# A change to a kernel

A Trainium2 kernel in raw Bass. Each change is traced through the code before it is run; then its result is given, and at the end why.

## The inputs

From the reference program:

~~~python
kernel_name = 'mk_macaron_d1_jaxref_r8_0dc3fc'
~~~

The reference program's inputs, by name, type and shape:

~~~text
L0_attn_hidden_states: float32 [16, 256, 128]
L0_attn_Wq: float32 [128, 128]
L0_attn_Wk: float32 [128, 128]
L0_attn_Wv: float32 [128, 128]
L0_attn_Wo: float32 [128, 128]
L0_ffn_gate_w: float32 [8, 128]
L0_ffn_expert_bias: float32 [8]
L0_ffn_w1: float32 [8, 128, 352]
L0_ffn_w2: float32 [8, 352, 128]
L0_ffn_w3: float32 [8, 128, 352]
~~~

## The kernel

This version passes the check below. Parts that the changes do not touch are left out, as marked.

~~~python
from contextlib import ExitStack
import concourse.bass as bass
import numpy as np
from concourse import mybir
P = 128
BATCH, SEQ, D = 16, 256, 128
HEADS, HD = 16, 8
PAIRS = HEADS // 2
EXPERTS, HIDDEN, TOP_K = 8, 352, 2
TILES = BATCH * SEQ // P
HALVES = 2
TH = TILES // HALVES
NB = BATCH // HALVES
NT = TOP_K * TH + EXPERTS - 1
HC = -(-HIDDEN // P)
HP = HC * P
LN_EPS = 1e-5
FAR = 1e30
SIDE = PAIRS * (NB + 1 - 3)
LOOPS = False
RG = TH // 4
RING = 4
NTERM = 7
STACK = 2 * HD * NTERM
F32, BF16, I32 = mybir.dt.float32, mybir.dt.bfloat16, mybir.dt.int32
ALU, ACT, AX = mybir.AluOpType, mybir.ActivationFunctionType, mybir.AxisListType
C_ID, C_BEFORE, C_ONES = 0, P, 2 * P
C_REV = 3 * P
C_STEP = C_REV + EXPERTS
C_TILE = C_STEP + TH
C_SEG = C_TILE + NT
C_END = C_SEG + EXPERTS * TH
def constants():
    c = np.zeros((P, C_END), np.float32)
    c[:, C_ID:C_ID + P] = np.eye(P)
    c[:, C_BEFORE:C_BEFORE + P] = np.triu(np.ones((P, P)), 1)
    c[:, C_ONES:C_ONES + P] = 1
    c[:, C_REV:C_STEP] = EXPERTS - np.arange(EXPERTS)
    c[:, C_STEP:C_TILE] = P * np.arange(TH)
    c[:, C_TILE:C_SEG] = np.arange(NT)
    c[:, C_SEG:] = np.tile(np.arange(TH) > 0, EXPERTS)
    return c
def wait(eng, sem, value):
    if not isinstance(value, int) or value > 0:
        eng.wait_ge(sem, value)
def steps(eng, first, last, low, high, body, unroll=2):
    high = low + (high - low) // unroll * unroll
    for i in range(first, low):
        body(i, i % unroll, i // unroll)
    if LOOPS:
        with eng.Fori(low // unroll, high // unroll) as j:
            for r in range(unroll):
                body(unroll * j + r, r, j)
    else:
        high = low
    for i in range(high, last):
        body(i, i % unroll, i // unroll)
def advance(side, ticks, i):
    for _ in range(ticks(i)):
        next(side, None)
def at(view, i):
    return view[:, bass.ds(i, 1)]
def one(view, i):
    return at(view, i).squeeze(1)
def build(nc, x, wq, wk, wv, wo, gate, bias, w1, w2, w3, consts, out):
    with ExitStack() as ctx:
        def sb(name, shape, dt=F32):
            return ctx.enter_context(nc.sbuf_tensor(name, shape, dt))
        def sem(name):
            return ctx.enter_context(nc.semaphore(name))
        X = sb("X", [P, TILES, D])
        CT = sb("CT", [P, C_END])
# ... lines 73 to 75 left out
        GATE = sb("GATE", [P, EXPERTS])
        BIAS = sb("BIAS", [P, EXPERTS])
# ... lines 78 to 81 left out
        amean, arstd = sb("amean", [P, TILES]), sb("arstd", [P, TILES])
# ... lines 83 to 106 left out
        xeT = sb("xeT", [P, 2, P])
        act1 = sb("act1", [P, 2, HIDDEN])
        hid = sb("hid", [P, 2, HP])
        hidT = sb("hidT", [P, 2, HP])
        ye = sb("ye", [P, RING, D])
        zeros = sb("zeros", [P, NT * 32])
        slots_in = [nc.dram_tensor(f"slots_in{h}", [NT * P, D], F32).ap() for h in range(HALVES)]
        slots_out = [nc.dram_tensor(f"slots_out{h}", [NT * P, D], F32).ap() for h in range(HALVES)]
        WQ, WK, WV, WO = (sb(n, [P, D]) for n in ("WQ", "WK", "WV", "WO"))
        identb = sb("identb", [P, P], BF16)
        xa, xaT = sb("xa", [P, 2, D]), sb("xaT", [P, SEQ])
        split = sb("split", [P, 2, 3, SEQ], BF16)
        resid = sb("resid", [P, 2, SEQ])
        QS = [sb(f"QS{q}", [P, PAIRS, 2, SEQ], BF16) for q in range(2)]
        KS = [sb(f"KS{q}", [P, PAIRS, SEQ], BF16) for q in range(2)]
        zrows = sb("zrows", [2, 4 * 2 * SEQ], BF16)
        V1 = [sb(f"V1_{q}", [P, 2, HEADS, 32]) for q in range(3)]
        PT = sb("PT", [P, 4, 2, SEQ])
        mx = sb("mx", [P, 2, PAIRS, 2])
        nm = sb("nm", [P, 2, 4 * PAIRS], BF16)
        nmT = sb("nmT", [4 * PAIRS, SEQ], BF16)
        oT = sb("oT", [P, HEADS // 4, SEQ])
        rsum, on = sb("rsum", [P, 2, HEADS]), sb("on", [P, 2, D])
        onT = sb("onT", [P, SEQ])
        scratch = nc.dram_tensor("stacks", [2, 2, 2, PAIRS, HD, NTERM, SEQ], BF16).ap()
        banks = ctx.enter_context(nc.psum_tensor("banks", [P, 8, 512], F32))
        PS = [banks[:, b, :] for b in range(8)]
        s_x = [sem(f"s_x{h}") for h in range(HALVES)]
        s_const = sem("s_const")
        s_w = sem("s_w")
        s_cleared = [sem(f"s_cleared{h}") for h in range(HALVES)]
        s_zero = sem("s_zero")
        s_dve = sem("s_dve")
        s_var, s_pow = sem("s_var"), sem("s_pow")
        s_xr, s_rt, s_rte, s_lg = sem("s_xr"), sem("s_rt"), sem("s_rte"), sem("s_lg")
        s_shift, s_exp = sem("s_shift"), sem("s_exp")
        s_rowsum, s_count = sem("s_rowsum"), sem("s_count")
        s_slot, s_rows, s_expert, s_lgread = sem("s_slot"), sem("s_rows"), sem("s_expert"), sem("s_lgread")
        s_scat = [sem(f"s_scat{h}") for h in range(HALVES)]
        s_xe = [sem(f"s_xe{r}") for r in range(RING)]
        s_xt, s_xte, s_u1, s_u3 = sem("s_xt"), sem("s_xte"), sem("s_u1"), sem("s_u3")
        s_act, s_hid, s_ht, s_hte = sem("s_act"), sem("s_hid"), sem("s_ht"), sem("s_hte")
        s_y, s_ye = sem("s_y"), sem("s_ye")
        s_st = [sem(f"s_st{r}") for r in range(RING)]
        GC = 4
        s_gath = [[sem(f"s_gath{h}_{c}") for c in range(GC)] for h in range(HALVES)]
        s_comb = sem("s_comb")
        s_out = sem("s_out")
        s_xa, s_at, s_ate, s_qk, s_v, s_ve = (sem(n) for n in ("s_xa", "s_at", "s_ate", "s_qk", "s_v", "s_ve"))
        s_hi, s_res, s_mid, s_lo, s_wr = (sem(n) for n in ("s_hi", "s_res", "s_mid", "s_lo", "s_wr"))
        s_stack = [[sem(f"s_stack{q}_{c}") for c in range(2)] for q in range(2)]
        s_mrow = [sem(f"s_mrow{q}") for q in range(2)]
        s_s, s_max, s_nm, s_nmt, s_nmte = (sem(n) for n in ("s_s", "s_max", "s_nm", "s_nmt", "s_nmte"))
        s_sc, s_exp2, s_av, s_ove = (sem(n) for n in ("s_sc", "s_exp2", "s_av", "s_ove"))
        s_ot, s_on, s_ont, s_onte, s_proj, s_add = (sem(n) for n in ("s_ot", "s_on", "s_ont", "s_onte",
                                                                     "s_proj", "s_add"))
        s_wa, s_vzero = sem("s_wa"), sem("s_vzero")
        chain = [0]
        def link(eng, ins):
            chain[0] += 1
            ins.then_inc(s_dve, 1)
            eng.wait_ge(s_dve, chain[0])
        block = ctx.enter_context(nc.Block())
        def norm_stats(eng, tiles, mean):
            for t in range(0, TH, 4):
                for i in range(t, t + 4):
# ... lines 173 to 185 left out
        def norm_root(eng, n, rstd):
            yield
            eng.wait_ge(s_pow, n + 1)
            link(eng, eng.tensor_tensor(rr[:], rough[:], rough[:], ALU.mult))
            link(eng, eng.scalar_tensor_tensor(rr[:], rr[:], -0.5, var[:], ALU.mult, ALU.mult))
            link(eng, eng.scalar_tensor_tensor(rstd, rr[:], 1.5, rough[:], ALU.add, ALU.mult))
            yield
        def norm_of_attention(eng, h, n):
            tiles = slice(h * TH, (h + 1) * TH)
            yield from norm_stats(eng, X[:, tiles, :], amean[:, tiles])
            yield from norm_root(eng, n, arstd[:, tiles])
        def route_vector(eng, g, n, h):
# ... lines 198 to 216 left out
            eng.wait_ge(s_lgread, (RG + 1) * g + RG)
            over_e = lambda a: a.unsqueeze(2).to_broadcast([P, TH, EXPERTS])
            over_t = lambda a: a.unsqueeze(1).to_broadcast([P, TH, EXPERTS])
            rev = over_t(CT[:, C_REV:C_STEP])
            link(eng, eng.tensor_reduce(colmax[:], logits[:], AX.X, ALU.max))
# ... lines 222 to 254 left out
            yield
            flat = lambda a: a[:].rearrange("p e t -> p (e t)")
            link(eng, eng.tensor_tensor_scan(flat(upto), CT[:, C_SEG:C_END], flat(taken), 0.0,
                                             ALU.mult, ALU.add))
            link(eng, eng.tensor_tensor(place[:], upto[:], taken[:], ALU.subtract))
# ... lines 260 to 262 left out
            et = [P, EXPERTS, TH]
            link(eng, eng.tensor_tensor(over[:], counts.unsqueeze(2).to_broadcast(et),
                                        CT[:, C_STEP:C_TILE].unsqueeze(1).to_broadcast(et), ALU.is_gt))
            link(eng, eng.tensor_reduce(tiles_of[:], over[:], AX.X, ALU.add))
            yield
# ... lines 268 to 272 left out
            yield
            link(eng, eng.tensor_tensor(place[:], place[:], start[:, :].unsqueeze(2).to_broadcast(et), ALU.add))
            for k in range(TOP_K):
                link(eng, eng.tensor_tensor(picked[:, k], chosen[:, k],
# ... lines 277 to 287 left out
            ne = [P, NT, EXPERTS]
            link(eng, eng.tensor_tensor(passed[:], CT[:, C_TILE:C_SEG].unsqueeze(2).to_broadcast(ne),
                                        last_tile[:, :].unsqueeze(1).to_broadcast(ne), ALU.is_ge))
            yield
            link(eng, eng.tensor_reduce(expert_f[:], passed[:], AX.X, ALU.add))
            link(eng, eng.tensor_scalar(expert_f[:], expert_f[:], float(EXPERTS - 1), None, ALU.min))
            eng.tensor_copy(expert[h][:], expert_f[:]).then_inc(s_expert, 1)
            yield
        def route_tensor(eng, g):
            for _ in range(9):
                yield
            for k in range(RG):
                eng.wait_ge(s_xr, TH * g + 4 * k + 4)
                wait(eng, s_lgread, (RG + 1) * g + k)
                for i in range(4):
                    last = eng.transpose(PS[7][:, i * P:(i + 1) * P], xr[:, i, :], ident)
                last.then_inc(s_rt, 1)
                yield
                yield
                eng.wait_ge(s_rte, RG * g + k + 1)
                for i in range(4):
                    last = eng.matmul(PS[7][:, i * EXPERTS:(i + 1) * EXPERTS], xrT[:, i, :], GATE[:],
                                      start=True, stop=True)
                last.then_inc(s_lg, 1)
                yield
                yield
            for _ in range(12):
                yield
            eng.wait_ge(s_rowsum, g + 1)
            eng.matmul(PS[7][:, 0:EXPERTS], CT[:, C_BEFORE:C_BEFORE + P], rowsum[:], start=True, stop=True)
            eng.matmul(PS[7][:, EXPERTS:2 * EXPERTS], ones, rowsum[:], start=True, stop=True)\
               .then_inc(s_count, 1)
            yield
        def route_scalar(eng, g):
            for _ in range(10):
                yield
            for k in range(RG):
                eng.wait_ge(s_rt, RG * g + k + 1)
                wait(eng, s_lg, RG * g + k)
                eng.copy(xrT[:].rearrange("p t n -> p (t n)"), PS[7]).then_inc(s_rte, 1)
                for _ in range(4):
                    yield
            eng.wait_ge(s_shift, g + 1)
            eng.activation(weight[:], shifted[:], ACT.Exp).then_inc(s_exp, 1)
            yield
        def root_gpsimd(eng, n):
            eng.wait_ge(s_var, n + 1)
            eng.tensor_tensor(rough[:], var[:], half_power[:], ALU.pow).then_inc(s_pow, 1)
        def scatter_gpsimd(eng, g, h):
            if g < HALVES:
                eng.wait_ge(s_cleared[h], 16)
            eng.wait_ge(s_slot, g + 1)
            for k in range(TOP_K):
                for t in range(TH):
                    if t % 4 == 0:
                        eng.wait_ge(s_rows, (TOP_K * g + k) * TH + t + 4)
                    eng.indirect_dma_start(slots_in[h], bass.IndirectOffsetOnAxis(ap=slot[h][:, k, t:t + 1], axis=0),
                                           rows[h][:, k, t, :], None).then_inc(s_scat[h], 16)
        def gather_gpsimd(eng, g, h):
            for r in range(RING):
                eng.wait_ge(s_st[r], 16 * stored(g + 1, r))
            per = TH // GC
            for c in range(GC):
                for t in range(c * per, (c + 1) * per):
                    for k in range(TOP_K):
                        eng.indirect_dma_start(rows[h][:, k, t, :], None, slots_out[h],
                                               bass.IndirectOffsetOnAxis(ap=slot[h][:, k, t:t + 1], axis=0))\
                           .then_inc(s_gath[h][c], 16)
        def combine_vector(eng, g, h):
            per = TH // GC
            for c in range(GC):
                eng.wait_ge(s_gath[h][c], 16 * TOP_K * per * (g // HALVES + 1))
                a, b = (rows[h][:, k, c * per:(c + 1) * per, :] for k in range(TOP_K))
                xc = X[:, h * TH + c * per:h * TH + (c + 1) * per, :]
                link(eng, eng.tensor_tensor(a, a, b, ALU.add))
                yield
                eng.scalar_tensor_tensor(xc, a, 0.5, xc, ALU.mult, ALU.add).then_inc(s_comb, 1)
                yield
            eng.wait_ge(s_comb, GC * (g + 1))
        def stored(g, r):
            return g * len(range(r, NT, RING))
        def expert_sync(eng, g, h):
            b = g * NT
            eng.wait_ge(s_scat[h], 16 * TOP_K * TH * (g // HALVES + 1))
            lag = RING + 2
            def body(i, r, j):
                fixed = isinstance(i, int)
                if not fixed or i < NT:
                    wait(eng, s_xt, b + i - RING + 1)
                    eng.dma_start(xe[:, r, :], slots_in[h][bass.ds(i * P, P), :]).then_inc(s_xe[r], 16)
                if not fixed or i >= lag:
                    eng.wait_ge(s_ye, b + i - lag + 1)
                    q = (r - lag) % RING
                    eng.dma_start(slots_out[h][bass.ds((i - lag) * P, P), :], ye[:, q, :]).then_inc(s_st[q], 16)
            steps(eng, 0, NT + lag, 2 * RING, NT, body, RING)
        def expert_tensor(eng, g, h, side, ticks):
            b = g * NT
            def number(i):
                return eng.value_load(expert[h][0:1, bass.ds(i, 1)], min_val=0, max_val=EXPERTS - 1)
            def turn(i, r, j):
                eng.wait_ge(s_xe[r], 16 * (stored(g, r) + 1 + j))
                wait(eng, s_xte, b + i)
                eng.transpose(PS[0][:, 0:P], xe[:, r, :], ident).then_inc(s_xt, 1)
            def up(i, r):
                e = number(i)
                eng.wait_ge(s_xte, b + i + 1)
                wait(eng, s_act, b + i - 1)
                eng.matmul(PS[2 + r][:, 0:HIDDEN], xeT[:, r, :], one(W1[:, :, :], e), start=True, stop=True)\
                   .then_inc(s_u1, 1)
                wait(eng, s_hid, b + i - 1)
                eng.matmul(PS[4 + r][:, 0:HIDDEN], xeT[:, r, :], one(W3[:, :, :], e), start=True, stop=True)\
                   .then_inc(s_u3, 1)
            def down(i, r):
                e = number(i)
                eng.wait_ge(s_hte, b + i + 1)
                wait(eng, s_ye, b + i)
                for c in range(HC):
                    last = eng.matmul(PS[1][:, 0:D], hidT[:, r, c * P:(c + 1) * P], one(W2[:, :, c, :], e),
                                      start=c == 0, stop=c == HC - 1)
                last.then_inc(s_y, 1)
            def turn_hidden(i, r):
                eng.wait_ge(s_hid, b + i + 1)
                wait(eng, s_hte, b + i)
                for c in range(HC):
                    last = eng.transpose(PS[6][:, c * P:(c + 1) * P], hid[:, r, c * P:(c + 1) * P], ident)
                last.then_inc(s_ht, 1)
            def body(i, r, j):
                fixed = isinstance(i, int)
                if not fixed or -1 <= i < NT - 1:
                    turn(i + 1, (r + 1) % RING, j + (r + 1) // RING)
                if not fixed or 0 <= i < NT:
                    up(i, r % 2)
                if not fixed or 2 <= i:
                    down(i - 2, r % 2)
                if not fixed or 1 <= i <= NT:
                    turn_hidden(i - 1, 1 - r % 2)
                advance(side, ticks, i)
            if g == 0:
                eng.wait_ge(s_w, 16 * (3 + EXPERTS))
            eng.wait_ge(s_expert, g + 1)
            steps(eng, -1, NT + 2, RING, NT - 1, body, RING)
        def expert_scalar(eng, g, side, ticks):
            b = g * NT
            def body(i, r, j):
                fixed = isinstance(i, int)
                if not fixed or -1 <= i < NT - 1:
                    eng.wait_ge(s_xt, b + i + 2)
# ... lines 435 to 447 left out
        def expert_vector(eng, g, side, ticks):
            b = g * NT
            def body(i, r, j):
                fixed = isinstance(i, int)
                if not fixed or i < NT:
                    eng.wait_ge(s_act, b + i + 1)
                    eng.wait_ge(s_u3, b + i + 1)
                    wait(eng, s_ht, b + i - 1)
                    eng.tensor_tensor(hid[:, r % 2, 0:HIDDEN], PS[4 + r % 2][:, 0:HIDDEN], act1[:, r % 2, :], ALU.mult)\
                       .then_inc(s_hid, 1)
                if not fixed or i >= 1:
                    eng.wait_ge(s_ht, b + i)
                    wait(eng, s_y, b + i - 2)
                    eng.tensor_copy(hidT[:, 1 - r % 2, :], PS[6][:, 0:HP]).then_inc(s_hte, 1)
                advance(side, ticks, i)
            steps(eng, 0, NT + 1, RING, NT - 1, body, RING)
        FILLS = ((2, 5), (5, 8), (8, 10), (10, 13), (13, 16), (), (), (0, 2))
        scale = float(HD) ** -0.5
        def fills(n, u):
            m = n + 1 + u // (PAIRS - 1)
            return [(m, f, f // 2, f % 2) for f in range(*FILLS[u])] if FILLS[u] and 0 <= m < BATCH else []
        def attention_tensor(eng, side, ticks):
            for n in range(-2, BATCH + 1):
                ahead, nxt, now, done = (0 <= n + 2 < BATCH, 0 <= n + 1 < BATCH, 0 <= n < BATCH, 0 <= n - 1 < BATCH)
                for u in range(PAIRS):
                    fill = maxima_scores(eng, fills(n, u))
                    next(fill, None)
                    if now:
                        q = n % 2
                        if u == 0:
                            eng.wait_ge(s_mrow[q], 32 * (n // 2 + 1))
                        for kt in range(2):
                            f = 2 * (PAIRS * n + u) + kt
                            wait(eng, s_exp2, f - 2)
                            eng.matmul(PS[f % 3], KS[q][:, u, kt * P:(kt + 1) * P],
                                       QS[q][:, u, :, :].rearrange("p e n -> p (e n)"),
                                       start=True, stop=True).then_inc(s_sc, 1)
                    next(fill, None)
                    if now and u > 0:
                        values(eng, n, u - 1)
                    next(fill, None)
                    if ahead and u == 0:
                        m = n + 2
                        eng.wait_ge(s_xa, 2 * (m + 1))
                        wait(eng, s_ve, m)
                        wait(eng, s_nmte, n + 1)
                        wait(eng, s_add, n - 1)
                        for i in range(2):
                            last = eng.transpose(PS[6][:, i * P:(i + 1) * P], xa[:, i, :], ident)
                        last.then_inc(s_at, 1)
                    if ahead and u == 1:
                        eng.wait_ge(s_ate, n + 3)
                        for part, w in enumerate((WQ, WK)):
                            last = eng.matmul(PS[6][:, part * SEQ:(part + 1) * SEQ], w[:], xaT[:],
                                              start=True, stop=True)
                        last.then_inc(s_qk, 1)
                    if ahead and u == 2:
                        eng.wait_ge(s_res, n + 3)
                        for kt in range(2):
                            last = eng.matmul(PS[6][:, kt * P:(kt + 1) * P], xaT[:, kt * P:(kt + 1) * P], WV[:],
                                              start=True, stop=True)
                        last.then_inc(s_v, 1)
                    if done and u in (3, 4):
                        qt = u - 3
                        eng.wait_ge(s_ove, 2 * n)
                        if u == 3:
                            eng.wait_ge(s_ve, min(n + 3, BATCH))
                            eng.wait_ge(s_nmte, min(n + 1, BATCH))
                            wait(eng, s_add, n - 1)
                        else:
                            eng.wait_ge(s_on, 2 * n - 1)
                        for c in range(HEADS // 4):
                            last = eng.transpose(PS[6][:, c * P:(c + 1) * P], oT[:, c, qt * P:(qt + 1) * P], ident)
                        last.then_inc(s_ot, 1)
                    if done and u == 6:
                        eng.wait_ge(s_on, 2 * n)
                        if nxt:
                            eng.wait_ge(s_nmte, n + 2)
                        for qt in range(2):
                            last = eng.transpose(PS[6][:, qt * P:(qt + 1) * P], on[:, qt, :], ident)
                        last.then_inc(s_ont, 1)
                    if nxt and u == 5:
                        eng.wait_ge(s_nm, n + 2)
                        if done:
                            eng.wait_ge(s_on, 2 * n)
                        elif ahead:
                            eng.wait_ge(s_ve, n + 3)
                        for qt in range(2):
                            last = eng.transpose(PS[6][0:4 * PAIRS, :].bitcast(BF16)[:, qt * P:(qt + 1) * P],
                                                 nm[:, qt, :], identb[:])
                        last.then_inc(s_nmt, 1)
                    if done and u == 7:
                        eng.wait_ge(s_onte, n)
                        for qt in range(2):
                            last = eng.matmul(PS[6][:, qt * P:(qt + 1) * P], onT[:, qt * P:(qt + 1) * P], WO[:],
                                              start=True, stop=True)
                        last.then_inc(s_proj, 1)
                    if now and u == PAIRS - 1:
                        values(eng, n, u)
                    advance(side, ticks, PAIRS * n + u)
        def maxima_scores(eng, todo):
            for m, f, pair, qt in todo:
                q = m % 2
                if f % 8 == 0:
                    eng.wait_ge(s_stack[q][f // 8], 80 * (m // 2 + 1))
                wait(eng, s_max, 2 * PAIRS * m + f - 1)
                for e in range(2):
                    last = eng.matmul(PS[3 + f % 2][:, e * SEQ:(e + 1) * SEQ],
                                      QS[q][:, pair, e, qt * P:(qt + 1) * P], KS[q][:, pair, :],
                                      start=True, stop=True)
                last.then_inc(s_s, 1)
                yield
        def values(eng, n, u):
            eng.wait_ge(s_exp2, 2 * (PAIRS * n + u + 1))
            if u == 0:
                eng.wait_ge(s_ve, n + 1)
            if u % 4 == 0:
                wait(eng, s_ove, 2 * n + u // 4)
            for e in range(2):
                j = (2 * u + e) % 4
                for kt in range(2):
                    last = eng.matmul(PS[5][32 * j:32 * j + 32, (u // 2 % 2) * SEQ:(u // 2 % 2 + 1) * SEQ],
                                      V1[n % 3][:, kt, 2 * u + e, :], PT[:, 2 * (u % 2) + kt, e, :],
                                      start=kt == 0, stop=kt == 1, tile_position=(0, 32 * j))
            last.then_inc(s_av, 1)
        def attention_scalar(eng, side, ticks):
            for n in range(-2, BATCH + 1):
                ahead, nxt, now, done = (0 <= n + 2 < BATCH, 0 <= n + 1 < BATCH, 0 <= n < BATCH, 0 <= n - 1 < BATCH)
                for u in range(PAIRS):
                    if now:
                        wait(eng, s_av, PAIRS * n + u - 1)
                        for kt in range(2):
                            f = 2 * (PAIRS * n + u) + kt
                            eng.wait_ge(s_sc, f + 1)
                            eng.activation(PT[:, f % 4].rearrange("p e n -> p (e n)"), PS[f % 3], ACT.Exp,
                                           scale=scale).then_inc(s_exp2, 1)
                    if u == 0 and done:
                        read_values(eng, n - 1, 1)
                    if u == 4 and now:
                        read_values(eng, n, 0)
                    if u == 0 and ahead:
                        eng.wait_ge(s_at, n + 3)
                        wait(eng, s_v, n + 2)
                        eng.copy(xaT[:], PS[6][:, 0:SEQ]).then_inc(s_ate, 1)
                    if u == 1 and ahead:
                        eng.wait_ge(s_qk, n + 3)
                        wait(eng, s_wr, 64 * (n + 2))
                        eng.copy(split[:, :, 0, :], PS[6][:, :].rearrange("p (s n) -> p s n", s=2)).then_inc(s_hi, 1)
                    if u == 2 and ahead:
                        eng.wait_ge(s_res, n + 3)
                        eng.copy(split[:, :, 1, :], resid[:, :, :]).then_inc(s_mid, 1)
                        q = (n + 2) % 3
                        eng.wait_ge(s_v, n + 3)
                        wait(eng, s_av, PAIRS * n)
                        eng.copy(V1[q][:, :, :, 0:HD],
                                 PS[6][:, 0:2 * P].rearrange("p (k a d) -> p k a d", k=2, d=HD)).then_inc(s_ve, 1)
                    if u == 6 and done:
                        eng.wait_ge(s_ont, n)
                        wait(eng, s_proj, n - 1)
                        eng.copy(onT[:], PS[6][:, 0:SEQ]).then_inc(s_onte, 1)
                    if u == 5 and nxt:
                        eng.wait_ge(s_nmt, n + 2)
                        if n + 1 > 0:
                            p = n % 2
                            eng.wait_ge(s_mrow[p], 32 * (n // 2 + 1))
                        eng.copy(nmT[:], PS[6][0:4 * PAIRS, :].bitcast(BF16)[:, 0:SEQ]).then_inc(s_nmte, 1)
                    advance(side, ticks, PAIRS * n + u)
        def read_values(eng, n, i):
            eng.wait_ge(s_av, PAIRS * n + 4 * (i + 1))
            wait(eng, s_ot, 2 * n)
            eng.copy(oT[:, 2 * i:2 * i + 2, :].rearrange("p c n -> p (c n)"), PS[5][:, :]).then_inc(s_ove, 1)
        def normed_pair(eng, n):
            wait(eng, s_at, n)
            for i in range(2):
                t = 2 * n + i
                eng.tensor_scalar(xa[:, i, :], X[:, t, :], amean[:, t:t + 1], arstd[:, t:t + 1],
                                  ALU.subtract, ALU.mult).then_inc(s_xa, 1)
        def attention_vector(eng, side, ticks):
            normed_pair(eng, 0)
            for n in range(-2, BATCH + 1):
                ahead, nxt, now, done = (0 <= n + 2 < BATCH, 0 <= n + 1 < BATCH, 0 <= n < BATCH, 0 <= n - 1 < BATCH)
                for u in range(PAIRS):
                    if u == 2 and ahead:
                        eng.wait_ge(s_hi, n + 3)
                        eng.tensor_tensor(resid[:], PS[6][:, :].rearrange("p (s n) -> p s n", s=2),
                                          split[:, :, 0, :], ALU.subtract).then_inc(s_res, 1)
                    for m, f, pair, qt in fills(n, u):
                        eng.wait_ge(s_s, 2 * PAIRS * m + f + 1)
                        if f == 0:
                            wait(eng, s_nm, m)
                        eng.tensor_reduce(mx[:, qt, pair, :], PS[3 + f % 2][:, :].rearrange("p (e n) -> p e n", e=2),
                                          AX.X, ALU.max).then_inc(s_max, 1)
                    if u == 2 and ahead:
                        eng.wait_ge(s_mid, n + 3)
                        eng.tensor_tensor(split[:, :, 2, :], resid[:], split[:, :, 1, :], ALU.subtract).then_inc(s_lo, 1)
                    if u in (3, 4) and done:
                        qt = u - 3
                        eng.wait_ge(s_ot, 2 * n - 1 + qt)
                        sums = PS[6][:, :].rearrange("p (a c) -> p a c", c=32)
                        link(eng, eng.reciprocal(rsum[:, qt, :], sums[:, :, HD]))
                        wait(eng, s_ont, n - 1)
                        eng.tensor_tensor(on[:, qt, :].rearrange("p (a d) -> p a d", d=HD), sums[:, :, 0:HD],
                                          rsum[:, qt, :].unsqueeze(2).to_broadcast([P, HEADS, HD]),
                                          ALU.mult).then_inc(s_on, 1)
                    if u == 4 and nxt:
                        eng.wait_ge(s_max, 2 * PAIRS * (n + 2))
                        wait(eng, s_nmt, n + 1)
                        m4 = mx[:].rearrange("p q r e -> p q (r e)")
                        n4 = nm[:].rearrange("p q (t m) -> p q t m", t=2)
                        link(eng, eng.tensor_scalar(n4[:, :, 0, :], m4, -1.0, None, ALU.mult))
                        eng.scalar_tensor_tensor(n4[:, :, 1, :], m4, -1.0, n4[:, :, 0, :], ALU.mult,
                                                 ALU.subtract).then_inc(s_nm, 1)
                    if u == 6 and 0 <= n + 3 < BATCH:
                        normed_pair(eng, n + 3)
                    if u == 7 and done:
                        eng.wait_ge(s_proj, n)
                        xb = X[:, 2 * n - 2:2 * n, :]
                        eng.tensor_tensor(xb, PS[6][:, 0:SEQ].rearrange("p (q n) -> p q n", q=2), xb,
                                          ALU.add).then_inc(s_add, 1)
                    advance(side, ticks, PAIRS * n + u)
        def attention_sync(eng):
            for n in range(-2, BATCH):
                if n + 2 < BATCH:
                    m, q = n + 2, n % 2
                    eng.wait_ge(s_lo, m + 1)
                    if m >= 2:
                        for c in range(2):
                            eng.wait_ge(s_stack[q][c], 80 * (m // 2))
                    flat = scratch[q].rearrange("s e r d t n -> s (e r d) t n")
                    for s, reps in ((0, 2), (1, 3)):
                        parts = 6 // reps
                        eng.dma_start(flat[s, :, 0:6, :].rearrange("c (a b) n -> c a (b n)", a=reps),
                                      split[:, s, 0:parts, :].rearrange("c b n -> c (b n)").unsqueeze(1)
                                      .to_broadcast([P, reps, parts * SEQ])).then_inc(s_wr, 16)
                    eng.dma_start(flat[0, :, 6, :], split[:, 0, 0, :]).then_inc(s_wr, 16)
                    eng.dma_start(flat[1, :, 6, :], split[:, 1, 2, :]).then_inc(s_wr, 16)
                    eng.wait_ge(s_wr, 64 * (m + 1))
                    stack(eng, n, m, 0)
                if 0 <= n + 1 < BATCH:
                    m, q = n + 1, (n + 1) % 2
                    eng.wait_ge(s_nmte, m + 1)
                    for t in range(2):
                        eng.dma_start(QS[q][STACK + t:STACK + t + 1].rearrange("p r e n -> p (r e) n"),
                                      nmT[2 * PAIRS * t:2 * PAIRS * (t + 1), :]).then_inc(s_mrow[q], 16)
                if n + 2 < BATCH:
                    stack(eng, n, n + 2, 1)
        def stack(eng, n, m, c):
            q = m % 2
            wait(eng, s_sc, 2 * (PAIRS * n + 4 * (c + 1)))
            pairs = slice(4 * c, 4 * c + 4)
            for e in range(2):
                for side, dst in ((0, QS[q][:, pairs, e, :]), (1, KS[q][:, pairs, :])):
                    eng.dma_start(dst[e * STACK // 2:(e + 1) * STACK // 2],
                                  scratch[q, side, e, pairs].rearrange("r d t n -> (d t) r n"))\
                       .then_inc(s_stack[q][c], 16)
            eng.dma_start(QS[q][STACK:STACK + 2, pairs, :, :].rearrange("p r e n -> p (r e n)"), zrows[:])\
               .then_inc(s_stack[q][c], 16)
        @block.sync
        def _(sp):
            xv = x.rearrange("(t p) d -> p t d", p=P)
            sp.dma_start(CT[:], consts).then_inc(s_const, 16)
            sp.dma_start(X[:, 0:TH, :], xv[:, 0:TH, :]).then_inc(s_x[0], 16)
            sp.dma_start(GATE[:], gate).then_inc(s_const, 16)
            sp.dma_start(BIAS[:], bias.partition_broadcast(P)).then_inc(s_const, 16)
            sp.dma_start(X[:, TH:TILES, :], xv[:, TH:TILES, :]).then_inc(s_x[1], 16)
            sp.wait_ge(s_zero, 1)
            for h in range(HALVES):
                sp.dma_start(slots_in[h].rearrange("(p r) d -> p (r d)", p=P).rearrange("p (a n) -> p a n", a=4),
                             zeros[:, :].unsqueeze(1).to_broadcast([P, 4, NT * 32])).then_inc(s_cleared[h], 16)
            sp.dma_start(W1[:], w1.rearrange("e d h -> d e h")).then_inc(s_w, 16)
            sp.dma_start(W3[:], w3.rearrange("e d h -> d e h")).then_inc(s_w, 16)
# ... lines 719 to 753 left out
            gather_gpsimd(pool, 1, 1)
            root_gpsimd(pool, 3)
            root_gpsimd(pool, 4)
            scatter_gpsimd(pool, 2, 0)
            root_gpsimd(pool, 5)
            scatter_gpsimd(pool, 3, 1)
            gather_gpsimd(pool, 2, 0)
            gather_gpsimd(pool, 3, 1)
        def none(i):
            return 0
        def late(i):
            return int(i >= 22)
        def twice(i):
            return 2 if i >= 0 else 0
        def in_attention(i):
            if i < PAIRS * (NB + 1):
                return int(i >= 3 * PAIRS)
            return 2 if i >= 0 else 0
        def idle(ticks):
            for _ in range(ticks):
                yield
        @block.scalar
        def _(act):
            for g in range(HALVES):
                for _ in route_scalar(act, g):
                    pass
            expert_scalar(act, 0, idle(0), none)
            expert_scalar(act, 1, idle(0), none)
            side = chained(idle(SIDE), route_scalar(act, 2))
            attention_scalar(act, side, in_attention)
            for _ in side:
                pass
            side = route_scalar(act, 3)
            expert_scalar(act, 2, side, twice)
            expert_scalar(act, 3, side, none)
        @block.tensor
        def _(pe):
            pe.wait_ge(s_const, 48)
            for g in range(HALVES):
                for _ in route_tensor(pe, g):
                    pass
            pe.wait_ge(s_zero, 4)
            expert_tensor(pe, 0, 0, idle(0), none)
            expert_tensor(pe, 1, 1, idle(0), none)
            pe.wait_ge(s_wa, 64)
            pe.wait_ge(s_vzero, 8)
            pe.wait_ge(s_ye, 2 * NT)
            pe.wait_ge(s_hte, 2 * NT)
            side = chained(idle(SIDE), route_tensor(pe, 2))
            attention_tensor(pe, side, in_attention)
            for _ in side:
                pass
            pe.wait_ge(s_exp2, 2 * PAIRS * BATCH)
            pe.wait_ge(s_ove, 2 * BATCH)
            pe.wait_ge(s_add, BATCH)
            side = route_tensor(pe, 3)
            expert_tensor(pe, 2, 0, side, twice)
            expert_tensor(pe, 3, 1, side, none)
        @block.vector
        def _(dve):
            dve.wait_ge(s_const, 48)
            for h in range(HALVES):
                dve.wait_ge(s_x[h], 16)
                for _ in route_vector(dve, h, h, h):
                    pass
            for q in range(2):
                dve.memset(QS[q][:].rearrange("p r e n -> p (r e n)").bitcast(F32), 0.0).then_inc(s_vzero, 1)
                dve.memset(KS[q][STACK // 32 * 32:P], 1.0).then_inc(s_vzero, 1)
            for q in range(3):
                dve.memset(V1[q][:, :, :, HD:32], 0.0).then_inc(s_vzero, 1)
            dve.memset(zrows[:], 0.0).then_inc(s_vzero, 1)
            dve.wait_ge(s_vzero, 8)
            for q in range(3):
                link(dve, dve.memset(V1[q][:, :, :, HD:HD + 1], 1.0))
            link(dve, dve.tensor_copy(identb[:], ident))
            expert_vector(dve, 0, idle(0), none)
            side = chained(combine_vector(dve, 0, 0), norm_of_attention(dve, 0, 2))
            expert_vector(dve, 1, side, late)
            for _ in side:
                pass
            side = chained(combine_vector(dve, 1, 1), norm_of_attention(dve, 1, 3),
                           idle(SIDE - 2 * GC - TH // 4 - 4), route_vector(dve, 2, 4, 0))
            attention_vector(dve, side, in_attention)
            for _ in side:
                pass
            dve.wait_ge(s_add, BATCH)
            side = route_vector(dve, 3, 5, 1)
            expert_vector(dve, 2, side, twice)
            for _ in side:
                pass
            expert_vector(dve, 3, idle(0), none)
            for h in range(HALVES):
                for _ in combine_vector(dve, 2 + h, h):
                    pass
def chained(*programs):
    for p in programs:
        yield from p
def kernel(L0_attn_hidden_states, L0_attn_Wq, L0_attn_Wk, L0_attn_Wv, L0_attn_Wo, L0_ffn_gate_w,
# ... lines 852 to 854 left out
    def turned(w):
        return np.ascontiguousarray(np.asarray(w).T)
    def by_parity(w):
        w = np.asarray(w).reshape(PAIRS, 2, HD, D)
        return np.ascontiguousarray(w.transpose(3, 1, 0, 2).reshape(D, D))
    arrays = {
        "x": np.ascontiguousarray(L0_attn_hidden_states).reshape(BATCH * SEQ, D),
        "wq": by_parity(L0_attn_Wq), "wk": by_parity(L0_attn_Wk),
        "wv": turned(L0_attn_Wv), "wo": turned(L0_attn_Wo),
# ... lines 864 to 868 left out
    aps = {n: nc.dram_tensor(f"in_{n}", a.shape, mybir.dt.from_np(a.dtype), kind="ExternalInput").ap()
           for n, a in arrays.items()}
    out = nc.dram_tensor("out_0", [BATCH * SEQ, D], F32, kind="ExternalOutput").ap()
    build(nc, *aps.values(), out)
    r = run_bass_kernel_spmd(nc, [{f"in_{n}": a for n, a in arrays.items()}], core_ids=[0])
    return r.results[0]["out_0"].reshape(BATCH, SEQ, D)
~~~

## The check

Each version is built for the chip and then run in the instruction-level simulator with its race detector on. The run must end, and the outputs must be finite and agree with the reference within bounds. A version can fail by a data race, a semaphore race, a deadlock, NaN or inf, wrong values, a read of memory that it has not written, or a refusal by the build. The simulator fills memory that was never written with NaN and refuses most reads of bytes that still belong to an earlier tile.

## Change 1, to the kernel above

~~~diff
--- before.py
+++ after.py
@@ -16,7 +16,7 @@
 HP = HC * P
 LN_EPS = 1e-5
 FAR = 1e30
-SIDE = PAIRS * (NB + 1 - 3)
+SIDE = PAIRS * (NB + 1 - 2)
 LOOPS = False
 RG = TH // 4
 RING = 4
@@ -120,7 +120,7 @@
         QS = [sb(f"QS{q}", [P, PAIRS, 2, SEQ], BF16) for q in range(2)]
         KS = [sb(f"KS{q}", [P, PAIRS, SEQ], BF16) for q in range(2)]
         zrows = sb("zrows", [2, 4 * 2 * SEQ], BF16)
-        V1 = [sb(f"V1_{q}", [P, 2, HEADS, 32]) for q in range(3)]
+        V1 = [sb(f"V1_{q}", [P, 2, HEADS, 32]) for q in range(4)]
         PT = sb("PT", [P, 4, 2, SEQ])
         mx = sb("mx", [P, 2, PAIRS, 2])
         nm = sb("nm", [P, 2, 4 * PAIRS], BF16)
@@ -153,7 +153,8 @@
         s_comb = sem("s_comb")
         s_out = sem("s_out")
         s_xa, s_at, s_ate, s_qk, s_v, s_ve = (sem(n) for n in ("s_xa", "s_at", "s_ate", "s_qk", "s_v", "s_ve"))
-        s_hi, s_res, s_mid, s_lo, s_wr = (sem(n) for n in ("s_hi", "s_res", "s_mid", "s_lo", "s_wr"))
+        s_hi, s_res, s_mid, s_lo = (sem(n) for n in ("s_hi", "s_res", "s_mid", "s_lo"))
+        s_wr = [sem(f"s_wr{q}") for q in range(2)]
         s_stack = [[sem(f"s_stack{q}_{c}") for c in range(2)] for q in range(2)]
         s_mrow = [sem(f"s_mrow{q}") for q in range(2)]
         s_s, s_max, s_nm, s_nmt, s_nmte = (sem(n) for n in ("s_s", "s_max", "s_nm", "s_nmt", "s_nmte"))
@@ -461,14 +462,14 @@
                     eng.tensor_copy(hidT[:, 1 - r % 2, :], PS[6][:, 0:HP]).then_inc(s_hte, 1)
                 advance(side, ticks, i)
             steps(eng, 0, NT + 1, RING, NT - 1, body, RING)
-        FILLS = ((2, 5), (5, 8), (8, 10), (10, 13), (13, 16), (), (), (0, 2))
+        FILLS = ((4, 6), (6, 8), (8, 11), (11, 14), (14, 16), (), (0, 2), (2, 4))
         scale = float(HD) ** -0.5
         def fills(n, u):
-            m = n + 1 + u // (PAIRS - 1)
+            m = n + 1 + (u >= 6)
             return [(m, f, f // 2, f % 2) for f in range(*FILLS[u])] if FILLS[u] and 0 <= m < BATCH else []
         def attention_tensor(eng, side, ticks):
-            for n in range(-2, BATCH + 1):
-                ahead, nxt, now, done = (0 <= n + 2 < BATCH, 0 <= n + 1 < BATCH, 0 <= n < BATCH, 0 <= n - 1 < BATCH)
+            for n in range(-3, BATCH + 1):
+                ahead, nxt, now, done = (0 <= n + 3 < BATCH, 0 <= n + 1 < BATCH, 0 <= n < BATCH, 0 <= n - 1 < BATCH)
                 for u in range(PAIRS):
                     fill = maxima_scores(eng, fills(n, u))
                     next(fill, None)
@@ -487,7 +488,7 @@
                         values(eng, n, u - 1)
                     next(fill, None)
                     if ahead and u == 0:
-                        m = n + 2
+                        m = n + 3
                         eng.wait_ge(s_xa, 2 * (m + 1))
                         wait(eng, s_ve, m)
                         wait(eng, s_nmte, n + 1)
@@ -496,13 +497,13 @@
                             last = eng.transpose(PS[6][:, i * P:(i + 1) * P], xa[:, i, :], ident)
                         last.then_inc(s_at, 1)
                     if ahead and u == 1:
-                        eng.wait_ge(s_ate, n + 3)
+                        eng.wait_ge(s_ate, n + 4)
                         for part, w in enumerate((WQ, WK)):
                             last = eng.matmul(PS[6][:, part * SEQ:(part + 1) * SEQ], w[:], xaT[:],
                                               start=True, stop=True)
                         last.then_inc(s_qk, 1)
                     if ahead and u == 2:
-                        eng.wait_ge(s_res, n + 3)
+                        eng.wait_ge(s_res, n + 4)
                         for kt in range(2):
                             last = eng.matmul(PS[6][:, kt * P:(kt + 1) * P], xaT[:, kt * P:(kt + 1) * P], WV[:],
                                               start=True, stop=True)
@@ -511,7 +512,7 @@
                         qt = u - 3
                         eng.wait_ge(s_ove, 2 * n)
                         if u == 3:
-                            eng.wait_ge(s_ve, min(n + 3, BATCH))
+                            eng.wait_ge(s_ve, min(n + 4, BATCH))
                             eng.wait_ge(s_nmte, min(n + 1, BATCH))
                             wait(eng, s_add, n - 1)
                         else:
@@ -531,7 +532,7 @@
                         if done:
                             eng.wait_ge(s_on, 2 * n)
                         elif ahead:
-                            eng.wait_ge(s_ve, n + 3)
+                            eng.wait_ge(s_ve, n + 4)
                         for qt in range(2):
                             last = eng.transpose(PS[6][0:4 * PAIRS, :].bitcast(BF16)[:, qt * P:(qt + 1) * P],
                                                  nm[:, qt, :], identb[:])
@@ -567,12 +568,12 @@
                 j = (2 * u + e) % 4
                 for kt in range(2):
                     last = eng.matmul(PS[5][32 * j:32 * j + 32, (u // 2 % 2) * SEQ:(u // 2 % 2 + 1) * SEQ],
-                                      V1[n % 3][:, kt, 2 * u + e, :], PT[:, 2 * (u % 2) + kt, e, :],
+                                      V1[n % 4][:, kt, 2 * u + e, :], PT[:, 2 * (u % 2) + kt, e, :],
                                       start=kt == 0, stop=kt == 1, tile_position=(0, 32 * j))
             last.then_inc(s_av, 1)
         def attention_scalar(eng, side, ticks):
-            for n in range(-2, BATCH + 1):
-                ahead, nxt, now, done = (0 <= n + 2 < BATCH, 0 <= n + 1 < BATCH, 0 <= n < BATCH, 0 <= n - 1 < BATCH)
+            for n in range(-3, BATCH + 1):
+                ahead, nxt, now, done = (0 <= n + 3 < BATCH, 0 <= n + 1 < BATCH, 0 <= n < BATCH, 0 <= n - 1 < BATCH)
                 for u in range(PAIRS):
                     if now:
                         wait(eng, s_av, PAIRS * n + u - 1)
@@ -586,18 +587,19 @@
                     if u == 4 and now:
                         read_values(eng, n, 0)
                     if u == 0 and ahead:
-                        eng.wait_ge(s_at, n + 3)
-                        wait(eng, s_v, n + 2)
+                        eng.wait_ge(s_at, n + 4)
+                        wait(eng, s_v, n + 3)
                         eng.copy(xaT[:], PS[6][:, 0:SEQ]).then_inc(s_ate, 1)
                     if u == 1 and ahead:
-                        eng.wait_ge(s_qk, n + 3)
-                        wait(eng, s_wr, 64 * (n + 2))
+                        eng.wait_ge(s_qk, n + 4)
+                        if n + 2 >= 0:
+                            eng.wait_ge(s_wr[n % 2], 64 * ((n + 2) // 2 + 1))
                         eng.copy(split[:, :, 0, :], PS[6][:, :].rearrange("p (s n) -> p s n", s=2)).then_inc(s_hi, 1)
                     if u == 2 and ahead:
-                        eng.wait_ge(s_res, n + 3)
+                        eng.wait_ge(s_res, n + 4)
                         eng.copy(split[:, :, 1, :], resid[:, :, :]).then_inc(s_mid, 1)
-                        q = (n + 2) % 3
-                        eng.wait_ge(s_v, n + 3)
+                        q = (n + 3) % 4
+                        eng.wait_ge(s_v, n + 4)
                         wait(eng, s_av, PAIRS * n)
                         eng.copy(V1[q][:, :, :, 0:HD],
                                  PS[6][:, 0:2 * P].rearrange("p (k a d) -> p k a d", k=2, d=HD)).then_inc(s_ve, 1)
@@ -624,11 +626,11 @@
                                   ALU.subtract, ALU.mult).then_inc(s_xa, 1)
         def attention_vector(eng, side, ticks):
             normed_pair(eng, 0)
-            for n in range(-2, BATCH + 1):
-                ahead, nxt, now, done = (0 <= n + 2 < BATCH, 0 <= n + 1 < BATCH, 0 <= n < BATCH, 0 <= n - 1 < BATCH)
+            for n in range(-3, BATCH + 1):
+                ahead, nxt, now, done = (0 <= n + 3 < BATCH, 0 <= n + 1 < BATCH, 0 <= n < BATCH, 0 <= n - 1 < BATCH)
                 for u in range(PAIRS):
                     if u == 2 and ahead:
-                        eng.wait_ge(s_hi, n + 3)
+                        eng.wait_ge(s_hi, n + 4)
                         eng.tensor_tensor(resid[:], PS[6][:, :].rearrange("p (s n) -> p s n", s=2),
                                           split[:, :, 0, :], ALU.subtract).then_inc(s_res, 1)
                     for m, f, pair, qt in fills(n, u):
@@ -638,7 +640,7 @@
                         eng.tensor_reduce(mx[:, qt, pair, :], PS[3 + f % 2][:, :].rearrange("p (e n) -> p e n", e=2),
                                           AX.X, ALU.max).then_inc(s_max, 1)
                     if u == 2 and ahead:
-                        eng.wait_ge(s_mid, n + 3)
+                        eng.wait_ge(s_mid, n + 4)
                         eng.tensor_tensor(split[:, :, 2, :], resid[:], split[:, :, 1, :], ALU.subtract).then_inc(s_lo, 1)
                     if u in (3, 4) and done:
                         qt = u - 3
@@ -657,8 +659,8 @@
                         link(eng, eng.tensor_scalar(n4[:, :, 0, :], m4, -1.0, None, ALU.mult))
                         eng.scalar_tensor_tensor(n4[:, :, 1, :], m4, -1.0, n4[:, :, 0, :], ALU.mult,
                                                  ALU.subtract).then_inc(s_nm, 1)
-                    if u == 6 and 0 <= n + 3 < BATCH:
-                        normed_pair(eng, n + 3)
+                    if u == 6 and 0 <= n + 4 < BATCH:
+                        normed_pair(eng, n + 4)
                     if u == 7 and done:
                         eng.wait_ge(s_proj, n)
                         xb = X[:, 2 * n - 2:2 * n, :]
@@ -666,9 +668,12 @@
                                           ALU.add).then_inc(s_add, 1)
                     advance(side, ticks, PAIRS * n + u)
         def attention_sync(eng):
-            for n in range(-2, BATCH):
-                if n + 2 < BATCH:
-                    m, q = n + 2, n % 2
+            for n in range(-3, BATCH):
+                if n < 0 <= n + 2:
+                    stack(eng, n, n + 2, 0)
+                    stack(eng, n, n + 2, 1)
+                if n + 3 < BATCH:
+                    m, q = n + 3, (n + 3) % 2
                     eng.wait_ge(s_lo, m + 1)
                     if m >= 2:
                         for c in range(2):
@@ -678,21 +683,22 @@
                         parts = 6 // reps
                         eng.dma_start(flat[s, :, 0:6, :].rearrange("c (a b) n -> c a (b n)", a=reps),
                                       split[:, s, 0:parts, :].rearrange("c b n -> c (b n)").unsqueeze(1)
-                                      .to_broadcast([P, reps, parts * SEQ])).then_inc(s_wr, 16)
-                    eng.dma_start(flat[0, :, 6, :], split[:, 0, 0, :]).then_inc(s_wr, 16)
-                    eng.dma_start(flat[1, :, 6, :], split[:, 1, 2, :]).then_inc(s_wr, 16)
-                    eng.wait_ge(s_wr, 64 * (m + 1))
-                    stack(eng, n, m, 0)
+                                      .to_broadcast([P, reps, parts * SEQ])).then_inc(s_wr[q], 16)
+                    eng.dma_start(flat[0, :, 6, :], split[:, 0, 0, :]).then_inc(s_wr[q], 16)
+                    eng.dma_start(flat[1, :, 6, :], split[:, 1, 2, :]).then_inc(s_wr[q], 16)
+                if n >= 0 and n + 2 < BATCH:
+                    stack(eng, n, n + 2, 0)
                 if 0 <= n + 1 < BATCH:
                     m, q = n + 1, (n + 1) % 2
                     eng.wait_ge(s_nmte, m + 1)
                     for t in range(2):
                         eng.dma_start(QS[q][STACK + t:STACK + t + 1].rearrange("p r e n -> p (r e) n"),
                                       nmT[2 * PAIRS * t:2 * PAIRS * (t + 1), :]).then_inc(s_mrow[q], 16)
-                if n + 2 < BATCH:
+                if n >= 0 and n + 2 < BATCH:
                     stack(eng, n, n + 2, 1)
         def stack(eng, n, m, c):
             q = m % 2
+            eng.wait_ge(s_wr[q], 64 * (m // 2 + 1))
             wait(eng, s_sc, 2 * (PAIRS * n + 4 * (c + 1)))
             pairs = slice(4 * c, 4 * c + 4)
             for e in range(2):
@@ -767,7 +773,7 @@
             return 2 if i >= 0 else 0
         def in_attention(i):
             if i < PAIRS * (NB + 1):
-                return int(i >= 3 * PAIRS)
+                return int(i >= 2 * PAIRS)
             return 2 if i >= 0 else 0
         def idle(ticks):
             for _ in range(ticks):
@@ -796,7 +802,7 @@
             expert_tensor(pe, 0, 0, idle(0), none)
             expert_tensor(pe, 1, 1, idle(0), none)
             pe.wait_ge(s_wa, 64)
-            pe.wait_ge(s_vzero, 8)
+            pe.wait_ge(s_vzero, 9)
             pe.wait_ge(s_ye, 2 * NT)
             pe.wait_ge(s_hte, 2 * NT)
             side = chained(idle(SIDE), route_tensor(pe, 2))
@@ -819,11 +825,11 @@
             for q in range(2):
                 dve.memset(QS[q][:].rearrange("p r e n -> p (r e n)").bitcast(F32), 0.0).then_inc(s_vzero, 1)
                 dve.memset(KS[q][STACK // 32 * 32:P], 1.0).then_inc(s_vzero, 1)
-            for q in range(3):
+            for q in range(4):
                 dve.memset(V1[q][:, :, :, HD:32], 0.0).then_inc(s_vzero, 1)
             dve.memset(zrows[:], 0.0).then_inc(s_vzero, 1)
-            dve.wait_ge(s_vzero, 8)
-            for q in range(3):
+            dve.wait_ge(s_vzero, 9)
+            for q in range(4):
                 link(dve, dve.memset(V1[q][:, :, :, HD:HD + 1], 1.0))
             link(dve, dve.tensor_copy(identb[:], ident))
             expert_vector(dve, 0, idle(0), none)
~~~

### Trace

1. Diff in order.
   - `SIDE` goes from 48 to 56.
   - `V1` gets a fourth buffer.
   - `s_wr` becomes `s_wr[q]`.
   - `FILLS`/`fills` retime maxima, with head n+2 from u=6.
   - Tensor, scalar and vector loops start at n=-3 and project head n+3 through `PS[6]`, `xaT`, `split`, `resid`; their counts rise by one.
   - V1 is indexed modulo 4.
   - Scalar's split guard uses `s_wr[n % 2]`.
   - `normed_pair` runs on n+4.
   - `attention_sync` writes scratch for n+3 and stacks n+2; `stack` gains the `s_wr` wait.
   - `in_attention` starts at 16.
   - `s_vzero` goes to 9, with four V1 memsets.

2. V1 space: 2*16*32*4 = 4096 more bytes per partition. Lines 73-106 declare other buffers and are partly left out, so the exact total cannot be formed. Reckoning visible sizes plus plausible sizes for weights and rows gives roughly 190 KiB against about 208 usable. The residue is only a risk.

3. Zeroing counts: QS 2, KS 2, V1 4, zrows 1, which is 9. Both visible waits use 9. Could sync read `zrows` early if an unseen line still waited for 8? `attention_sync` at n=-3 stacks nothing (n+2=-1), then waits `s_lo` >= 1. Vector's first lo comes after `dve.wait_ge(s_vzero, 9)`, so the zrows bytes are ordered anyway.

4. V1 rotation. Scalar at n writes `V1[(n+3)%4]`, the slot of head n-1. `wait(eng, s_av, PAIRS * n)` means all eight value groups of heads up to n-1 are done. At n=4 it writes slot 3, last read by head 3, with s_av >= 32. `values` waits `s_ve` >= n+1 before reading slot n%4. The ones in column HD are memset in all four, and the copy covers only 0:HD.

5. Fill coverage. Head m gets f 0-1 and 2-3 at iteration m-2, u=6,7, then 4-5, 6-7, 8-10, 11-13, 14-15 at iteration m-1, u=0..4. That is 16 in order. The largest group is 3, and the tensor loop calls `next(fill)` three times per u. Banks 3 and 4 alternate: f waits s_max >= 16m+f-1, which includes the reduce of f-2. At u=4 vector waits s_max >= 16(n+2), exactly heads 0..n+1 finished. Is `mx` overwritten too soon by f=0 of head n+2 at u=6? `if f == 0: wait(eng, s_nm, m)` asks for n+2, reached by the u=4 operation of the same iteration. Ordered.

6. Split and scratch, first trips.
   - Sync n=-3: waits s_lo 1, writes head 0, s_wr[0]=64.
   - n=-2: `stack(0)` waits s_wr[0] >= 64, both chunks issue; then head 1 is written under s_lo 2.
   - n=-1: `stack(1)` waits s_wr[1] >= 64; writing head 2 waits s_stack[0][c] >= 80, then comes mrow of head 0.
   - n=0: writes head 3 after s_stack[1] >= 80; `stack(0,2,0)` waits s_wr[0] >= 128 and s_sc >= 8.
   - n=5: head 8 on q=0 waits s_stack[0] >= 320, met by heads 0, 2, 4, 6; head 6 was stacked at n=4.
   - n=12 writes head 15; n=13 stacks head 15; n=14 sends mrow 15.

   The scratch read and write in one iteration use opposite q.

7. Does scalar overwrite `split` while DMA still reads it? At n it waits s_wr[n%2] >= 64*((n+2)//2+1), the full count for head n+2. n=-2 gives s_wr[0] 64, n=-1 gives s_wr[1] 64, n=4 gives s_wr[0] 256 for heads 0, 2, 4, 6. The mid part follows on scalar and the lo part waits `s_mid`. The Trainium skill's DMA page says only the full increment means the data has landed and that an increment total shared by in-flight DMAs can mislead. Head m+2 posts on s_wr[q] only after s_stack[q], which follows the wait for head m, so every threshold is a full total.

8. QS/KS reuse. `stack(n, n+2, c)` writes the buffer of head n, pairs 4c..4c+3, after s_sc >= 2*(8n+4(c+1)), so those scores have run. The maxima of head n were finished before its mrow, on which its scores waited. Tensor at (n,6) f=0 waits s_stack[q][0] >= 80*(m//2+1), and f=8 at (n+1,2) waits chunk 1; each total is five DMAs of 16, zrows among them. The mrow for head n+1 goes to the other q and follows s_nmte, hence follows its maxima. No overlap remains.

9. A possible cycle: sync at n blocks on s_lo n+4 before `stack(n,n+2,0)`, which tensor needs at u=6. The lo comes at vector u=2. It needs s_mid, which needs scalar u=2 with s_av 8n+1 from `values(n,1)`. Tensor issues that in u=2 after the second fill; the third, f=10, needs only the reduce of f=8, which vector does after resid. Resid needs s_hi at scalar u=1, whose s_wr was issued in sync iteration n-1. Everything points backwards. Mrow n+1 needs s_nmte from scalar u=5 and precedes chunk 1, which is needed only at (n+1,2). No cycle.

10. `PS[6]` order. At u=0, head n+3 waits s_ve n+3, s_nmte n+1 and s_add n-1, the last readers of iteration n-1. u=1 waits s_ate n+4, u=2 waits s_res n+4, which follows the hi copy. u=3 waits s_ve min(n+4,16). At u=5, n=-1 and n=0 take the `elif`, waiting s_ve 3 and 4; later trips wait s_on 2n. For n>=13 nothing is projected, and u=3 still waits s_nmte and s_add. The PSUM page's ban on two engines in one bank is respected by each wait.

11. `xa`, `xaT`: `normed_pair(n+4)` at u=6 waits s_at n+4, the transpose of head n+3. `xaT` is rewritten after s_v n+3, so the previous V matmul is done. First trip: pair 0 before the loop, pair 1 at n=-3.

12. Does head 8 read `amean`/`arstd` before half 1 is normalised? Previously i=46 with ticks from 24: 22 turns. Now `normed_pair(8)` is at n=4, u=6, i=38, with ticks from 16: again 22. The idle formula allots 16 to combine and norm, though norm_stats is partly left out. Vector blocks for the gathers, which do not depend on attention.

13. Route start: ticks 16..71 are 56 = `SIDE`, so routing of half 0 still begins at i=72, after the add of pair 7 at i=71. Tensor and scalar idle the same 56. The body of route_vector is partly left out, but its position relative to the adds is unchanged.

14. Forecast: every altered threshold agrees with its producer at first, middle and last trips. The riskiest new access is the DRAM read in `stack` without the former immediate wait; it is closed by `eng.wait_ge(s_wr[q], 64 * (m // 2 + 1))`. The remaining doubt is unseen SBUF space. A pass is expected.

Verdict before the run: it passes the check (chance of passing: 88 in 100).

### Result

The version passed the check.

## Why change 1 passed

A near version read memory that it had not written, or went out of bounds:

~~~text
RuntimeError: Attempt to read data for sbuf tensor arstd (id: 18) accessed memory that's uninitialized
~~~

From that version to this one:

~~~diff
--- before.py
+++ after.py
@@ -17,5 +17,5 @@
 LN_EPS = 1e-5
 FAR = 1e30
-SIDE = PAIRS * (NB + 1 - 3)
+SIDE = PAIRS * (NB + 1 - 2)
 LOOPS = False
 RG = TH // 4
@@ -774,5 +774,5 @@
         def in_attention(i):
             if i < PAIRS * (NB + 1):
-                return int(i >= 3 * PAIRS)
+                return int(i >= 2 * PAIRS)
             return 2 if i >= 0 else 0
         def idle(ticks):
~~~

The easiest place to break was the head start of `normed_pair`, because only program order on the vector engine puts the writes of the statistics, and the `link` waits behind them, ahead of it. The change moves it from `normed_pair(eng, n + 3)` to `normed_pair(eng, n + 4)`. Pair 8 reads tiles 16 and 17, the first of the second half, so it needs the `arstd` that the side program `norm_of_attention(dve, 1, 3)` writes. Pair 8 is normalised at n=4, u=6, i=38.

The side program advances once per slot from the slot that `in_attention` names. With `i >= 2 * PAIRS`, i=16 to 37 gives 22 turns before that read. `idle(SIDE - 2 * GC - TH // 4 - 4)` allots 8 + 4 + 4 = 16 turns to combine and norm, and the last of these writes `arstd`. So 22 is enough.

The near version kept `3 * PAIRS`: i=24 to 37 is 14 turns, two short. Its message, "sbuf tensor arstd ... accessed memory that's uninitialized", names exactly that buffer. `SIDE` = 56 matches the eight extra turns, so routing still starts at i=72, after the add of pair 7 at i=71.

The deciding rule comes from the code: the generator must have executed its write before the consumer is issued. The message confirms it. Part of `norm_stats` is not printed; its turn count is taken from the idle formula.

On a chip. No chip run of this version is shown, and a pass in the simulator leaves that open.

The trace in hindsight. The forecast was right. Step 12 decided it: it found the read of `amean`/`arstd` for pair 8, counted 22 turns and set them against 16. It did not say how close the old threshold came (14 turns), and step 14 named the scratch read in `stack` as riskiest instead.

Step 9 is false in "s_av 8n+1 from `values(n,1)`": 8n+1 is reached by `values(n,0)`, issued at tensor u=1, while `values(n,1)` brings 8n+2. Its finding of no cycle stands.

Step 2's "roughly 190 KiB" was a guess over left-out buffers; the pass settles the space doubt. Step 12 rested on the idle formula for the partly left-out `norm_stats`, and step 13 on the partly left-out `route_vector`.

To carry over. When a software pipeline reads its inputs one iteration earlier, count the turns of the interleaved side program that produces them up to the first read of its output, and move its start threshold and its idle padding together.
